# Attention mixing followed by a top-2 routed mixture-of-experts feed-forward layer

A Trainium2 kernel in raw Bass, and a series of changes to it. Each change is traced through the code, then its result is given.

The kernel runs in two stages, with one hand-written instruction stream for each engine and semaphores between them. `run_units` walks over NU units of four 128-token tiles in a software pipeline: PE transposes, projects and attends into fixed PSUM banks, ACT normalises and exponentiates, DVE does the statistics, the residual sums and the choice of two experts, and Pool scatters token rows into `sorted_rows`. A matmul over `seen` then counts the rows of each expert, and DVE turns the counts into tables such as `slot_row`. `run_slots` walks over NS row tiles in a ring of 16 `xs` buffers that SP loads from `sorted_rows`, and the engines apply each tile's expert and scale each row of the result by its weight. Counters raised for each unit or slot order the writers and readers of each buffer and bank.

## The inputs

The reference program's inputs, by name, type and shape:

~~~text
x: float32 [16, 16, 16, 128]
L0_conv_Wq: float32 [128, 64]
L0_conv_bq: float32 [64]
L0_conv_Wk: float32 [128, 64]
L0_conv_bk: float32 [64]
L0_conv_Wv: float32 [128, 64]
L0_conv_bv: float32 [64]
L0_conv_Wr: float32 [64, 128]
L0_conv_br: float32 [128]
L0_ffn_Wg: float32 [128, 8]
L0_ffn_W1: float32 [8, 128, 384]
L0_ffn_W2: float32 [8, 384, 128]
L0_ffn_W3: float32 [8, 128, 384]
L0_ffn_b3: float32 [8, 384]
~~~

## The kernel

This version passes the check below. Parts that the changes do not touch are left out, as marked.

~~~python
from contextlib import ExitStack
import concourse.bass as bass
from concourse import mybir
F32 = mybir.dt.float32
F32R = mybir.dt.float32r
BF16 = mybir.dt.bfloat16
I32 = mybir.dt.int32
U32 = mybir.dt.uint32
ALU = mybir.AluOpType
ACT = mybir.ActivationFunctionType
AX = mybir.AxisListType
P = 128
LN_C_EPS = 1e-6
LN_T_EPS = 1e-5
def ds(start, size):
    return slice(start, start + size) if isinstance(start, int) else bass.ds(start, size)
class Step:
    def __init__(self, pair, offset):
        self.pair, self.offset = pair, offset
        self.par = offset % 2
        self.half = pair + offset // 2
        self.n = pair * 2 + offset
    def shift(self, k):
        return Step(self.pair, self.offset + k)
class Slot:
    def __init__(self, rnd, offset, ring, tiles):
        self.rnd, self.offset, self.size, self.tiles = rnd, offset, ring, tiles
        self.n = rnd * ring + offset
        self.par = offset % 2
        self.ring = offset % ring
        self.round = rnd + offset // ring
    def shift(self, k):
        return Slot(self.rnd, self.offset + k, self.size, self.tiles)
    def has(self, k):
        return not isinstance(self.n, int) or 0 <= self.n + k < self.tiles
def build(nc, x, Wq, bq, Wk, bk, Wv, bv, Wr, br, Wg, W1, W2, W3, b3, out):
    B, H, W, C = x.shape
    TOK = B * H * W
    NT = TOK // P
    DIM = Wq.shape[1]
    VDIM = Wk.shape[1]
    E, _, F = W1.shape
    TPU = 4
    NU = NT // TPU
    IMG = H * W
    K = 2
    KF = F // P
    REGION = TOK + P
    NS = (K * TOK + E * (P - 1)) // P
    SPARE = NS - K * TOK // P
    LOADED_FIRST = 3
    EARLY = 3
    ROW = P + 2
    RING = 16
    RESULTS = 8
    LAST_RING = 4
    FILLED_FIRST = 8
    DEST, WEIGHT = P, P + 1
    assert IMG == 2 * P and C == P and 2 * DIM == P and 2 * VDIM == P and NU % 2 == 0
    assert E == NU and LOADED_FIRST == EARLY < E
    x_tok = x.rearrange("b h w c -> (b h w) c").rearrange("(b p s) c -> p b (s c)", p=P, s=2)
    out_tok = out.rearrange("b h w c -> (b h w) c").rearrange("(b p s) c -> p b (s c)", p=P, s=2)
    sorted_rows = nc.dram_tensor("sorted_rows", [E * REGION + SPARE * P, ROW], F32)
    result_rows = nc.dram_tensor("result_rows", [K * TOK + (E + SPARE) * P, P], F32)
    with ExitStack() as ctx:
        def sb(name, shape, dt=F32):
            return ctx.enter_context(nc.sbuf_tensor(name, shape, dt))
        def sem(name):
            return ctx.enter_context(nc.semaphore(name))
        bank = [ctx.enter_context(nc.psum_tensor(f"bank{i}", [P, 512], F32)) for i in range(8)]
# ... lines 71 to 81 left out
        pad_rows = sb("pad_rows", [P, E + SPARE, ROW])
        wkv = sb("wkv", [P, P])
        bkv = sb("bkv", [P, 1])
        wq = sb("wq", [P, DIM])
        bq_col = sb("bq_col", [DIM, 1])
        wr = sb("wr", [DIM, C])
        br_all = sb("br_all", [P, C])
        wq_t = sb("wq_t", [DIM, C])
        wqr = sb("wqr", [P, C])
        bq_wide = sb("bq_wide", [DIM, P])
        bqr = sb("bqr", [P, C])
        wg = sb("wg", [P, E])
        w_all = sb("w_all", [P, E, 3, F])
# ... lines 95 to 141 left out
        slot_e = sb("slot_e", [1, NS])
        slot_first = sb("slot_first", [1, NS])
        slot_in = sb("slot_in", [1, NS])
        slot_base = sb("slot_base", [1, NS])
        slot_row = sb("slot_row", [1, NS], I32)
        slot_expert = sb("slot_expert", [1, NS], I32)
        filled_up = sb("filled_up", [1, RING], I32)
        filled_i = sb("filled_i", [1, RING], I32)
        filled_f = sb("filled_f", [1, RING])
        is_filled = sb("is_filled", [1, RING])
        rows_needed = sb("rows_needed", [1, RING], I32)
        ring_up = sb("ring_up", [1, RING])
        ring_upi = sb("ring_upi", [1, RING], I32)
        before_last = sb("before_last", [1, RING], I32)
        ring_tiles = sb("ring_tiles", [1, RING], I32)
        first_half = sb("first_half", [1, RING], I32)
        xs = [sb(f"xs{i}", [P, ROW]) for i in range(RING)]
        xs_hi = [sb(f"xs_hi{i}", [P, P], F32R) for i in range(2)]
# ... lines 160 to 164 left out
        UC = TPU * C
# ... lines 166 to 185 left out
        wqr_sb = sem("wqr_sb")
        x_in = [sem(f"x_in{i}") for i in range(2)]
        var_ready = sem("var_ready")
        rough_ready = sem("rough_ready")
        shift_ready = sem("shift_ready")
        proj_in = sem("proj_in")
        br_added = sem("br_added")
        inv_ready = sem("inv_ready")
        xn_ready = sem("xn_ready")
        xnt_ps = sem("xnt_ps")
        xnt_sb = sem("xnt_sb")
        kv_ps = sem("kv_ps")
        kv_bias = sem("kv_bias")
# ... lines 199 to 236 left out
        half_table = sem("half_table")
        waited_sp = sem("waited_sp")
        pads_in = sem("pads_in")
        xs_in = [sem(f"xs_in{i}") for i in range(RING)]
# ... lines 241 to 257 left out
        res_ready = sem("res_ready")
        out_done = sem("out_done")
        POOL_CONSTS = 8
        RANK = TPU * E
        EXPERT_LOADS = 16 * (2 + KF)
        SCATTERS = K * TPU
        ROWS_FILLED = 16 * SCATTERS * (NU // 2 - 1)
        ROWS_ALL = 16 * SCATTERS * (NU // 2)
        block = ctx.enter_context(nc.Block())
        def at_least(eng, semaphore, value):
            if not (isinstance(value, int) and value <= 0):
                eng.wait_ge(semaphore, value)
        def wait_in_front(eng, own, *waits):
            for semaphore, value in waits:
                eng.wait_ge(semaphore, value)
            eng.sem_inc(own, 1)
        def exists(u):
            return 0 <= u.n < NU
        def has_norms(m):
            return 0 <= m.n < NU + 3
        def mean_var_read(n):
            return [] if isinstance(n, int) and n <= 0 else [(shift_ready, n)]
        def wait_norms(eng, m):
            if exists(m.shift(-1)):
                eng.wait_ge(xn_ready, m.n)
            else:
                at_least(eng, tn_ready, m.n - 3)
        def run_units(iteration):
            for i in range(-3, NU + 2):
                iteration(Step(0, i))
        def run_slots(eng, head, tail, before, load=None):
            before(Slot(0, 0, RING, NS))
            rounds = (NS - 1) // RING
# ... lines 291 to 306 left out
        def pad_region(eng, e):
            n_rows = eng.value_load(count_i[0:1, e:e + 1], min_val=0, max_val=TOK)
            eng.dma_start(sorted_rows[ds(n_rows + e * REGION, P), :], pad_rows[:, e, :]).then_inc(pads_in, 16)
# ... lines 310 to 318 left out
        def _(sp):
            def load_x(u):
                at_least(sp, x_in[u.par], u.half * 16)
                sp.dma_start(x_all[:, ds(u.n * TPU, TPU), :].rearrange("p (b s) c -> p b (s c)", s=2),
                             x_tok[:, ds(u.n * 2, 2), :]).then_inc(x_in[u.par], 16)
# ... lines 324 to 327 left out
            for u in range(1, 4):
                load_x(Step(0, u))
            def load_experts_of(first, last, done):
                sp.dma_start(w_all[:, first:last, 0, :], W1[first:last].rearrange("e c f -> c e f")).then_inc(done, 16)
                sp.dma_start(w_all[:, first:last, 1, :], W3[first:last].rearrange("e c f -> c e f")).then_inc(done, 16)
                for k in range(KF):
                    sp.dma_start(w_all[:, first:last, 2, k * C:(k + 1) * C],
                                 W2[first:last, k * P:(k + 1) * P, :].rearrange("e p d -> p e d")).then_inc(done, 16)
            load_experts_of(0, LOADED_FIRST, early_in)
            for u in range(4, NU):
                load_x(Step(0, u))
            load_experts_of(LOADED_FIRST, E, late_in)
            sp.dma_start(b3_all[:].rearrange("p e f -> p (e f)"),
                         b3.rearrange("e f -> (e f)").partition_broadcast(P)).then_inc(b3_in, 16)
            sp.wait_ge(pool_consts, POOL_CONSTS)
            for i in range(SPARE):
                first = E * REGION + i * P
                sp.dma_start(sorted_rows[first:first + P, :], pad_rows[:, E + i, :]).then_inc(pads_in, 16)
            def free_rows(u):
                sp.wait_ge(scattered[u.par], u.half * (16 * SCATTERS) + 16 * SCATTERS)
                sp.sem_inc(rows_free, 1)
            sp.sem_inc(rows_free, 2)
# ... lines 350 to 356 left out
            def load_rows(q, b):
                s = q * RING + b
                at_least(sp, y_out[b], q * 16)
                first = sp.value_load(slot_row[0:1, ds(s, 1)], min_val=0, max_val=E * REGION + (SPARE - 1) * P)
                if isinstance(s, int) and s == 0:
                    sp.wait_ge(pads_in, 16 * (E + SPARE))
                    sp.wait_ge(scattered[0], 16 * SCATTERS * (NU // 2))
                if isinstance(s, int) and s < FILLED_FIRST:
                    rows = sp.value_load(rows_needed[0:1, s:s + 1], min_val=ROWS_FILLED, max_val=ROWS_ALL)
                    wait_in_front(sp, waited_sp, (scattered[1], rows))
                elif isinstance(s, int) and s == FILLED_FIRST:
                    sp.wait_ge(scattered[1], ROWS_ALL)
                sp.dma_start(xs[b][:], sorted_rows[ds(first, P), :]).then_inc(xs_in[b], 16)
            for b in range(RING):
                load_rows(0, b)
            with sp.Fori(1, NS // RING) as q:
                for b in range(RING):
                    load_rows(q, b)
            for b in range(NS % RING):
                load_rows(NS // RING, b)
            def load_results(u, k):
                at_least(sp, y_in[u.ring][k], u.round * 16)
                src = result_rows[ds(u.n * TPU * P + k * TOK, TPU * P), :]
                sp.dma_start(both[:, ds((u.n * K + k) * UC, UC)].rearrange("p (b m) -> p b m", b=2),
                             src.rearrange("(b p s) c -> p b (s c)", p=P, s=2)).then_inc(y_in[u.ring][k], 16)
            def load_half(k):
                for o in range(LAST_RING):
                    load_results(Slot(0, o, LAST_RING, NU), k)
                with sp.Fori(1, NU // LAST_RING) as q:
                    for o in range(LAST_RING):
                        load_results(Slot(q, o, LAST_RING, NU), k)
            sp.wait_ge(half_table, 1)
            for b in range(RING):
                count = sp.value_load(first_half[0:1, b:b + 1], min_val=16, max_val=16 * ((NS + RING - 1) // RING))
                wait_in_front(sp, waited_sp, (y_out[b], count))
            load_half(0)
            for b in range(RING):
# ... lines 394 to 396 left out
        def _(pe):
            def transpose_wq():
                pe.wait_ge(proj_in, 16 * 3)
                nc.tensor.transpose(bank[4][0:DIM, 0:P], wq[:], ident[:]).then_inc(wq_t_ps, 1)
            def weights_product():
                pe.wait_ge(wq_t_sb, 1)
                nc.tensor.matmul(bank[5][:, 0:C], wq_t[:], wr[:], start=True, stop=True).then_inc(wqr_ps, 1)
                pe.wait_ge(bq_wide_ready, 1)
                nc.tensor.matmul(bank[5][:, C:2 * C], bq_wide[:], wr[:], start=True, stop=True).then_inc(wqr_ps, 1)
            def transpose_xn(u):
                pe.wait_ge(xn_ready, u.n + 1)
                at_least(pe, xnt_sb, u.n)
                for t in range(TPU):
                    last = nc.tensor.transpose(bank[0][:, t * P:(t + 1) * P], xn[u.par][:, t, :], ident[:])
                last.then_inc(xnt_ps, 1)
            def project_kv(u):
                pe.wait_ge(xnt_sb, u.n + 1)
                at_least(pe, exp_done, u.n)
                nc.tensor.matmul(bank[1][:], wkv[:], xn_t[:], start=True, stop=True).then_inc(kv_ps, 1)
            def transpose_probs(u):
                wait_in_front(pe, waited_pe, (probs_ready, u.n + 1), *([(pk_sb, u.n)] if exists(u.shift(-1)) else []))
                for t in range(TPU):
                    last = nc.tensor.transpose(bank[2][:, t * VDIM:(t + 1) * VDIM],
                                               probs[u.par][0:VDIM, t // 2, (t % 2) * P:(t % 2 + 1) * P],
                                               ident[0:VDIM, 0:VDIM])
                last.then_inc(pk_ps, 1)
            def weigh_tokens(u):
                pe.wait_ge(pk_sb, u.n + 1)
                at_least(pe, mix_sb, u.n)
                for m in range(2):
                    for s in range(2):
                        last = nc.tensor.matmul(bank[3][:, m * VDIM:(m + 1) * VDIM], xn[u.par][:, 2 * m + s, :],
                                                pk[:, 2 * m + s, :], start=(s == 0), stop=(s == 1))
                last.then_inc(xk_ps, 1)
            def mix_channels(u):
                pe.wait_ge(xk_sb, u.n + 1)
                at_least(pe, wqr_sb, 2)
                for m in range(2):
                    last = nc.tensor.matmul(bank[3][VDIM:P, P + m * C:P + (m + 1) * C],
                                            xk[:, m * VDIM:(m + 1) * VDIM], wqr[:], start=True, stop=True)
                last.then_inc(mix_ps, 1)
            def attend(u):
                pe.wait_ge(mix_sb, u.n + 1)
                at_least(pe, x1_ready, u.n)
                for t in range(TPU):
                    m, s = t // 2, t % 2
                    o = bank[4][:, t * C:(t + 1) * C]
                    last = nc.tensor.matmul(o, probs[u.par][VDIM:P, m, s * P:(s + 1) * P],
                                            mix[VDIM:P, m * C:(m + 1) * C], start=True, stop=True)
                last.then_inc(attn_ps, 1)
            def transpose_tn(u):
                pe.wait_ge(tn_ready, u.n + 1)
                at_least(pe, tnt_sb, u.n)
                for t in range(TPU):
                    last = nc.tensor.transpose(bank[5][:, t * P:(t + 1) * P], row_buf[u.par][:, t, 0, 0:C], ident[:])
                last.then_inc(tnt_ps, 1)
            def route(u):
                pe.wait_ge(tnt_sb, u.n + 1)
                at_least(pe, rows_ready, u.n)
                for t in range(TPU):
                    last = nc.tensor.matmul(bank[6][:, t * E:(t + 1) * E], tn_t[:, t * P:(t + 1) * P], wg[:],
                                            start=True, stop=True)
                last.then_inc(logits_ps, 1)
            def count_rows(o, done):
                nc.tensor.matmul(o, all_ones[:], seen[:], start=True, stop=True).then_inc(done, 1)
            def rank(u):
                pe.wait_ge(member_ready, u.n + 1)
                o = bank[6][:, RANK:RANK + TPU * E]
                nc.tensor.matmul(o, earlier[:], member[:].rearrange("p t e -> p (t e)"),
                                 start=True, stop=False)
                nc.tensor.matmul(o.rearrange("p (t e) -> p t e", e=E), all_ones[:],
                                 seen[:].unsqueeze(1).broadcast_to([P, TPU, E]), start=False, stop=False)
                for t in range(TPU - 1):
                    rest = TPU - 1 - t
                    last = nc.tensor.matmul(o[:, (t + 1) * E:TPU * E].rearrange("p (t e) -> p t e", e=E), all_ones[:],
                                            member[:, t:t + 1, :].broadcast_to([P, rest, E]),
                                            start=False, stop=(rest == 1))
                last.then_inc(rank_ps, 1)
            def keep_busy(n, o=bank[7]):
                for _ in range(n):
                    nc.tensor.matmul(o[:].rearrange("p (a b) -> p a b", a=4), all_ones[:],
                                     all_ones[:].unsqueeze(1).broadcast_to([P, 4, P]), start=True, stop=True)
            def iteration(i):
                later, new, old, rated = i.shift(2), i.shift(1), i.shift(-1), i.shift(-2)
                if exists(i):
                    transpose_probs(i)
                if exists(rated):
                    if rated.n == NU - 1:
                        pe.wait_ge(rows_ready, NU - 1)
                        count_rows(bank[7][:, E:2 * E], counts_ps)
                    rank(rated)
                if exists(i):
                    weigh_tokens(i)
                    mix_channels(i)
                if exists(new):
                    project_kv(new)
                if exists(i):
                    attend(i)
                if exists(old):
                    transpose_tn(old)
                if i.n == -2:
                    transpose_wq()
                if exists(later):
                    transpose_xn(later)
                if i.n == -2:
                    weights_product()
                if exists(old):
                    route(old)
                if i.n in (-1, 0):
                    keep_busy(8)
            pe.wait_ge(dve_consts, 2)
            keep_busy(10)
            pe.wait_ge(pool_consts, POOL_CONSTS)
            pe.wait_ge(kv_in, 16 * 4)
            run_units(iteration)
            pe.wait_ge(rows_ready, NU)
            count_rows(bank[7][:, 0:E], counts_ps)
            keep_busy(24, bank[0])
            pe.wait_ge(table_ready, 1)
            pe.wait_ge(early_lo_ready, EARLY)
            pe.wait_ge(w_lo_ready, E - EARLY)
            def transpose_rows(s):
                at_least(pe, xs_lo_ready, s.n)
                pe.wait_ge(xs_in[s.ring], 16 * s.round + 16)
                nc.tensor.transpose(bank[0][:, 0:P], xs[s.ring][:, 0:P], ident[:]).then_inc(xst_ps, 1)
            def up(s, e):
                if not s.has(1):
                    pe.wait_ge(xs_lo_ready, s.n + 1)
                for j in range(2):
# ... lines 526 to 528 left out
                    nc.tensor.matmul(o, xs_lo[s.par][:], w[0], start=False, stop=False)
                    nc.tensor.matmul(o, xs_hi[s.par][:], w[1], start=False, stop=True).then_inc((h_ps, g_ps)[j], 1)
            def transpose_act(s):
                pe.wait_ge(act_ready, s.n + 1)
                for k in range(KF):
                    last = nc.tensor.transpose(bank[5 + s.par][:, k * P:(k + 1) * P],
                                               act_rows[s.par][:, k * P:(k + 1) * P], ident[:])
                last.then_inc(actt_ps, 1)
# ... lines 537 to 549 left out
            def head(s):
                if s.has(1):
                    transpose_rows(s.shift(1))
                if s.has(0):
                    up(s, experts[s.offset])
            def tail(s):
                if s.has(-1):
                    transpose_act(s.shift(-1))
                if s.has(-2):
                    down(s.shift(-2), experts[s.offset - 2])
            run_slots(pe, head, tail, transpose_rows,
                      lambda s: load_experts(s, experts, mybir.EngineType.PE))
        @block.scalar
        def _(act):
            for dst, src in ((wq[:], Wq), (wr[:], Wr), (bq_col[:], bq.unsqueeze(1))):
                act.dma_start(dst, src).then_inc(proj_in, 16)
            for dst, src in ((br_all[:], br.partition_broadcast(P)), (wg[:], Wg)):
                act.dma_start(dst, src).then_inc(small_in, 16)
            nc.scalar.preload_act_table_set("natural_log_exp_and_others")
            def copy_wq():
                act.wait_ge(wq_t_ps, 1)
                nc.scalar.activation(wq_t[:], bank[4][0:DIM, 0:P], ACT.Copy).then_inc(wq_t_sb, 1)
            def copy_products():
                act.wait_ge(wqr_ps, 2)
                nc.scalar.activation(wqr[:], bank[5][:, 0:C], ACT.Copy).then_inc(wqr_sb, 1)
                nc.scalar.activation(bqr[:], bank[5][:, C:2 * C], ACT.Copy).then_inc(wqr_sb, 1)
            def normalise_x(u):
                act.wait_ge(shift_ready, u.n + 1)
                at_least(act, xk_ps, u.n - 1)
                for t in range(TPU):
                    last = nc.scalar.activation(xn[u.par][:, t, :],
                                                x_all[:, ds(u.n * TPU + t, 1), :].rearrange("p a c -> p (a c)"),
                                                ACT.Identity, bias=shift[:, 0, t:t + 1], scale=rstd[:, 0, t:t + 1])
                last.then_inc(xn_ready, 1)
            def copy_xnt(u):
                act.wait_ge(xnt_ps, u.n + 1)
                at_least(act, kv_ps, u.n)
                nc.scalar.activation(xn_t[:], bank[0][:], ACT.Copy).then_inc(xnt_sb, 1)
            def exp_kv(u):
                act.wait_ge(kv_bias, u.n + 1)
# ... lines 590 to 601 left out
            def copy_pk(u):
                act.wait_ge(pk_ps, u.n + 1)
                at_least(act, xk_ps, u.n)
                nc.scalar.activation(pk[:], bank[2][:, 0:TPU * VDIM].rearrange("p (t v) -> p t v", t=TPU),
                                     ACT.Copy).then_inc(pk_sb, 1)
            def copy_xk(u):
                act.wait_ge(xk_ps, u.n + 1)
                at_least(act, mix_ps, u.n)
                nc.scalar.activation(xk[:], bank[3][:, 0:P], ACT.Copy).then_inc(xk_sb, 1)
# ... lines 611 to 619 left out
            def copy_tnt(u):
                act.wait_ge(tnt_ps, u.n + 1)
                at_least(act, logits_ps, u.n)
                nc.scalar.activation(tn_t[:], bank[5][:], ACT.Copy).then_inc(tnt_sb, 1)
            def round_weights(u):
                act.wait_ge(late_in, EXPERT_LOADS)
                nc.scalar.activation(w_up[:, ds(u.n, 1), :, 0, :].rearrange("p a j f -> p (a j) f"),
                                     w_all[:, ds(u.n, 1), 0:2, :].rearrange("p a j f -> p (a j) f"),
                                     ACT.Copy).then_inc(w_hi_ready, 1)
                nc.scalar.activation(w_down[:, ds(u.n, 1), :, 0, :].rearrange("p a k c -> p (a k) c"),
                                     w_all[:, ds(u.n, 1), 2, :].rearrange("p a (k c) -> p (a k) c", k=KF),
                                     ACT.Copy).then_inc(w_hi_ready, 1)
            def rough_rstd(m):
                act.wait_ge(var_ready, m.n + 1)
                at_least(act, shift_ready, m.n)
                nc.scalar.activation(log_var[:], var_eps[:], ACT.Ln).then_inc(log_steps, 1)
                act.wait_ge(log_steps, m.n + 1)
                nc.scalar.activation(rough[:], log_var[:], ACT.Exp, scale=-0.5).then_inc(rough_ready, 1)
            def exp_gap(u):
                act.wait_ge(gap_ready, u.n + 1)
                nc.scalar.activation(gap_exp[:], gap[:], ACT.Exp).then_inc(gap_exp_ready, 1)
            def iteration(i):
                later, new, old = i.shift(2), i.shift(1), i.shift(-1)
                if has_norms(later):
                    rough_rstd(later)
                if exists(i):
                    copy_pk(i)
                if exists(new):
                    copy_xnt(new)
                if i.n == -1:
                    copy_products()
                if exists(i):
                    copy_xk(i)
                if exists(old):
                    normalise_t(old)
                if exists(later):
                    normalise_x(later)
                if i.n == -2:
                    copy_wq()
                if exists(new):
                    exp_kv(new)
                if exists(old):
                    copy_tnt(old)
                if exists(new):
                    normalise_probs(new)
                if exists(old):
                    exp_gap(old)
                if 0 <= i.n < E - EARLY:
                    round_weights(i.shift(EARLY))
            run_units(iteration)
            act.wait_ge(count_ready, 1)
            for e in range(1, E, 2):
                pad_region(act, e)
            act.wait_ge(rows_ready, NU)
            nc.scalar.activation(warm[:], gap_exp[0:1, 0:1], ACT.Silu)
            def copy_rows_t(s):
                act.wait_ge(xst_ps, s.n + 1)
                at_least(act, g_ps, s.n - 1)
                at_least(act, xs_lo_ready, s.n - 1)
                nc.scalar.activation(xs_hi[s.par][:], bank[0][:, 0:P], ACT.Copy).then_inc(xs_hi_ready, 1)
            def silu(s):
                act.wait_ge(h_ps, s.n + 1)
                at_least(act, act_ready, s.n - 1)
                nc.scalar.activation(silu_h[s.par][:], bank[1 + s.par][:, 0:F], ACT.Silu).then_inc(silu_ready, 1)
            def copy_act_t(s):
                act.wait_ge(actt_ps, s.n + 1)
                at_least(act, y_ps, s.n - 1)
                nc.scalar.activation(act_hi[s.par][:], bank[5 + s.par][:, 0:F], ACT.Copy).then_inc(act_hi_ready, 1)
            def scale_result(s):
                act.wait_ge(y_ps, s.n + 1)
                at_least(act, y_sum, s.n - 1)
                nc.scalar.activation(y_parts[s.par][:].rearrange("p a c -> p (a c)"),
                                     bank[7][:, 0:2 * C], ACT.Copy,
                                     scale=xs[s.ring][:, WEIGHT:WEIGHT + 1]).then_inc(y_sb, 1)
            def head(s):
                if s.has(1):
                    copy_rows_t(s.shift(1))
                if s.has(0):
                    silu(s)
            def tail(s):
                if s.has(-1):
                    copy_act_t(s.shift(-1))
                if s.has(-2):
                    scale_result(s.shift(-2))
            run_slots(act, head, tail, copy_rows_t)
            def store(u):
                act.wait_ge(res_ready, u.n + 1)
                act.dma_start(out_tok[:, ds(u.n * 2, 2), :],
                              both[:, ds((u.n * K + 1) * UC, UC)].rearrange("p (b m) -> p b m", b=2)
                              ).then_inc(out_done, 16)
# ... lines 710 to 714 left out
        def _(dve):
# ... lines 716 to 725 left out
            def after(ins, semaphore, value):
                ins.then_inc(semaphore, 1)
                dve.wait_ge(semaphore, value)
            def stats_of_x(u):
                wait_in_front(dve, waited_dve, (x_in[u.par], u.half * 16 + 16))
                for t in range(TPU):
                    last = nc.vector.bn_stats(stats[:, 0, t, :],
                                              x_all[:, ds(u.n * TPU + t, 1), :].rearrange("p a c -> p (a c)"))
                last.then_inc(bn_c_steps, 1)
                wait_in_front(dve, waited_dve, (bn_c_steps, u.n * 2 + 1), *mean_var_read(u.n))
                for t in range(TPU):
                    last = nc.vector.bn_aggr(mean_var[:, 0, t, :], stats[:, 0, t, :])
                last.then_inc(bn_c_steps, 1)
            def stats_of_x1(u):
                wait_in_front(dve, waited_dve, (x1_ready, u.n + 1))
                for t in range(TPU):
                    last = nc.vector.bn_stats(stats[:, 1, t, :],
# ... lines 743 to 748 left out
            def add_eps(m):
# ... lines 750 to 752 left out
                at_least(dve, bn_t_steps, (m.n - 2) * 2)
                nc.vector.tensor_tensor(var_eps[:], mean_var[:, :, :, 1], eps[:], ALU.add).then_inc(var_ready, 1)
            def find_shift(m):
                dve.wait_ge(rough_ready, m.n + 1)
# ... lines 757 to 759 left out
                      newton_steps, m.n * 3 + 2)
                wait_norms(dve, m)
                after(nc.vector.scalar_tensor_tensor(out=rstd[:], in0=newton[1][:], scalar=1.5, in1=rough[:],
                                                     op0=ALU.add, op1=ALU.mult), newton_steps, m.n * 3 + 3)
                nc.vector.scalar_tensor_tensor(out=shift[:], in0=mean_var[:, :, :, 0], scalar=-1.0, in1=rstd[:],
                                               op0=ALU.mult, op1=ALU.mult).then_inc(shift_ready, 1)
            def add_br(u):
                if u.n == 0:
                    dve.wait_ge(small_in, 16 * 2)
                dve.wait_ge(xn_ready, u.n + 1)
                x = x_all[:, ds(u.n * TPU, TPU), :]
                nc.vector.tensor_tensor(x, x, br_all[:].unsqueeze(1).broadcast_to([P, TPU, C]),
                                        ALU.add).then_inc(br_added, 1)
            def add_mix_bias(u):
                dve.wait_ge(mix_ps, u.n + 1)
                at_least(dve, attn_ps, u.n)
                nc.vector.tensor_tensor(mix[VDIM:P, :].rearrange("p (m c) -> p m c", m=2),
                                        bank[3][VDIM:P, P:P + 2 * C].rearrange("p (m c) -> p m c", m=2),
                                        bqr[VDIM:P, :].unsqueeze(1).broadcast_to([VDIM, 2, C]),
                                        ALU.add).then_inc(mix_sb, 1)
            def max_kv(u):
                dve.wait_ge(kv_ps, u.n + 1)
                after(nc.vector.tensor_reduce(neg_max[:], bank[1][:].rearrange("p (m n) -> p m n", m=2), AX.X,
                                              ALU.max, negate=True), max_steps, u.n + 1)
                nc.vector.tensor_scalar(exp_bias[:], neg_max[:], bkv[:, 0:1], bkv[:, 0:1],
                                        ALU.subtract, ALU.add).then_inc(kv_bias, 1)
            def invert_sums(u):
                dve.wait_ge(exp_done, u.n + 1)
                at_least(dve, probs_ready, u.n)
                nc.vector.reciprocal(inv_sum[:], exp_sum[:]).then_inc(inv_ready, 1)
            def add_x(u):
                dve.wait_ge(br_added, u.n + 1)
                dve.wait_ge(attn_ps, u.n + 1)
                nc.vector.tensor_tensor(x1_all[:, ds(u.n * TPU, TPU), :],
                                        bank[4][:].rearrange("p (t c) -> p t c", t=TPU),
                                        x1_all[:, ds(u.n * TPU, TPU), :], ALU.add).then_inc(x1_ready, 1)
            def choose_pair(u):
                wait_in_front(dve, waited_dve, (logits_ps, u.n + 1))
                for t in range(TPU):
                    last = nc.vector.max(top[:, t, :], bank[6][:, t * E:(t + 1) * E])
                after(last, pick_steps, u.n * 3 + 1)
                nc.vector.tensor_tensor(gap[:], top[:, :, 1], top[:, :, 0], ALU.subtract).then_inc(gap_ready, 1)
            def choose_experts(u):
                for t in range(TPU):
# ... lines 804 to 806 left out
                after(nc.vector.tensor_tensor(
                    chosen[:], iota_e[:].unsqueeze(1).unsqueeze(1).broadcast_to([P, K, TPU, E]),
                    top_idx[:, :, 0:K].rearrange("p t k -> p k t").unsqueeze(3).broadcast_to([P, K, TPU, E]),
                    ALU.is_equal), pick_steps, u.n * 3 + 3)
                nc.vector.tensor_tensor(member[:], chosen[:, 0], chosen[:, 1], ALU.add).then_inc(member_ready, 1)
            def split_weights(u):
                done = (u.n - EARLY) * 2
                dve.wait_ge(w_hi_ready, done + 1)
                nc.vector.tensor_tensor(w_up[:, ds(u.n, 1), :, 1, :].rearrange("p a j f -> p (a j) f"),
                                        w_all[:, ds(u.n, 1), 0:2, :].rearrange("p a j f -> p (a j) f"),
                                        w_up[:].bitcast(F32)[:, ds(u.n, 1), :, 0, :].rearrange("p a j f -> p (a j) f"),
                                        ALU.subtract)
                dve.wait_ge(w_hi_ready, done + 2)
                nc.vector.tensor_tensor(w_down[:, ds(u.n, 1), :, 1, :].rearrange("p a k c -> p (a k) c"),
                                        w_all[:, ds(u.n, 1), 2, :].rearrange("p a (k c) -> p (a k) c", k=KF),
                                        w_down[:].bitcast(F32)[:, ds(u.n, 1), :, 0, :].rearrange("p a k c -> p (a k) c"),
                                        ALU.subtract).then_inc(w_lo_ready, 1)
            def weigh_and_place(u):
                rows_i = row_buf[u.par][:].bitcast(I32)
# ... lines 826 to 842 left out
                with nc.allow_low_precision("whole numbers below 2^24, and sums of up to four ones"):
                    nc.vector.tensor_reduce(position[u.par][:], place_of[:], AX.X, ALU.add)
                    after(nc.vector.tensor_reduce(member_sum[:], member[:].rearrange("p t e -> p e t"), AX.X, ALU.add),
                          place_steps, u.n * 3 + 3)
                nc.vector.tensor_tensor(seen[:], seen[:], member_sum[:], ALU.add).then_inc(rows_ready, 1)
            def iteration(i):
                later, new, old, rated = i.shift(2), i.shift(1), i.shift(-1), i.shift(-2)
                if exists(rated):
                    weigh_and_place(rated)
                if has_norms(later):
                    find_shift(later)
                if i.n == -2:
                    dve.wait_ge(proj_in, 16 * 3)
                    nc.vector.tensor_copy(bq_wide[:], bq_col[:].broadcast_to([DIM, P])).then_inc(bq_wide_ready, 1)
                    dve.wait_ge(kv_in, 16 * 4)
                if exists(i.shift(3)):
                    stats_of_x(i.shift(3))
                if exists(i):
                    add_br(i)
                    add_mix_bias(i)
                if exists(new):
                    max_kv(new)
                if exists(i):
                    add_x(i)
                if exists(new):
                    invert_sums(new)
                if exists(i):
                    stats_of_x1(i)
                if has_norms(i.shift(3)):
                    add_eps(i.shift(3))
                if exists(old):
                    choose_pair(old)
                    choose_experts(old)
                if 0 < i.n <= E - EARLY:
                    split_weights(i.shift(EARLY - 1))
            run_units(iteration)
            chain = [0]
            def link(ins):
                chain[0] += 1
                after(ins, table_steps, chain[0])
            dve.wait_ge(counts_ps, 2)
            nc.vector.tensor_copy(count_i[:], bank[7][0:1, 0:E]).then_inc(count_ready, 1)
            nc.vector.tensor_copy(filled_up[:], bank[7][0:1, E:E + 1].broadcast_to([1, RING]))
            link(nc.vector.tensor_scalar(count_up[:], bank[7][0:1, 0:E], float(P - 1), None, ALU.add))
            link(nc.vector.tensor_single_scalar(filled_i[:], filled_up[:], P.bit_length() - 1, ALU.arith_shift_right))
            nc.vector.tensor_copy(filled_f[:], filled_i[:])
            link(nc.vector.tensor_single_scalar(tiles_i[:], count_up[:], P.bit_length() - 1, ALU.arith_shift_right))
            link(nc.vector.tensor_copy(tiles_f[:], tiles_i[:]))
            run = tiles_f
            for i in range(E.bit_length() - 1):
                d = 1 << i
                nc.vector.tensor_copy(ends[i][:, 0:d], run[:, 0:d])
# ... lines 895 to 898 left out
            nc.vector.tensor_reduce(slot_e[:], past[:], AX.X, ALU.add)
            link(nc.vector.tensor_tensor(past_tiles[:], past[:], tiles_f[:].unsqueeze(1).broadcast_to([1, NS, E]),
                                         ALU.mult))
            nc.vector.tensor_scalar(slot_expert[:], slot_e[:], float(E - 1), None, ALU.min)
            link(nc.vector.tensor_reduce(slot_first[:], past_tiles[:], AX.X, ALU.add))
            link(nc.vector.tensor_tensor(slot_in[:], iota_s[:], slot_first[:], ALU.subtract))
            nc.vector.tensor_tensor(is_filled[:], iota_s[:, 0:RING], filled_f[:], ALU.is_lt)
            link(nc.vector.tensor_scalar(slot_base[:], slot_e[:], float(REGION), None, ALU.mult))
            link(nc.vector.tensor_scalar(rows_needed[:], is_filled[:], -float(ROWS_ALL - ROWS_FILLED), float(ROWS_ALL),
                                         ALU.mult, ALU.add))
            nc.vector.scalar_tensor_tensor(out=slot_row[:], in0=slot_in[:], scalar=float(P), in1=slot_base[:],
                                           op0=ALU.mult, op1=ALU.add).then_inc(table_ready, 1)
            link(nc.vector.tensor_tensor(before_last[:], ring_up[:], run[:, E - 2:E - 1].broadcast_to([1, RING]), ALU.add))
            link(nc.vector.tensor_single_scalar(ring_tiles[:], before_last[:], RING.bit_length() - 1,
                                                ALU.arith_shift_right))
            nc.vector.tensor_scalar(first_half[:], ring_tiles[:], 1.0, 16.0, ALU.max, ALU.mult).then_inc(half_table, 1)
            dve.wait_ge(table_ready, 1)
            dve.wait_ge(b3_in, 16)
            def add_b3(s, e):
                dve.wait_ge(g_ps, s.n + 1)
                nc.vector.tensor_tensor(gate[s.par][:], bank[3 + s.par][:, 0:F],
                                        b3_all[:, ds(e, 1), :].rearrange("p a f -> p (a f)"),
                                        ALU.add).then_inc(gate_ready, 1)
            def gated(s):
                dve.wait_ge(gate_ready, s.n + 1)
                dve.wait_ge(silu_ready, s.n + 1)
                at_least(dve, actt_ps, s.n - 1)
                nc.vector.tensor_tensor(act_rows[s.par][:], silu_h[s.par][:], gate[s.par][:],
                                        ALU.mult).then_inc(act_ready, 1)
            def split_rows(s):
                dve.wait_ge(xs_hi_ready, s.n + 1)
                at_least(dve, g_ps, s.n - 1)
                nc.vector.tensor_tensor(xs_lo[s.par][:], bank[0][:, 0:P], xs_hi[s.par][:].bitcast(F32),
                                        ALU.subtract).then_inc(xs_lo_ready, 1)
            def split_act(s):
                dve.wait_ge(act_hi_ready, s.n + 1)
                at_least(dve, y_ps, s.n - 1)
                nc.vector.tensor_tensor(act_lo[s.par][:], bank[5 + s.par][:, 0:F], act_hi[s.par][:].bitcast(F32),
                                        ALU.subtract).then_inc(act_lo_ready, 1)
            dve_experts = {}
            def head(s):
# ... lines 940 to 944 left out
            def tail(s):
                if s.has(-1):
                    split_act(s.shift(-1))
# ... lines 948 to 987 left out
            def iteration(i):
                if exists(i.shift(-2)):
                    scatter_rows(i.shift(-2))
            pool.wait_ge(dve_consts, 1)
            def round_early(e):
                nc.gpsimd.tensor_copy(w_up[:, e, :, 0, :], w_all[:, e, 0:2, :])
                nc.gpsimd.tensor_copy(w_down[:, e, :, 0, :],
                                      w_all[:, e, 2, :].rearrange("p (k c) -> p k c", k=KF)).then_inc(early_hi_ready, 1)
# ... lines 996 to 1021 left out
            def step(s):
                if s.has(1):
                    sum_result(s.shift(1))
                scatter_result(s)
# ... lines 1026 to 1034 left out
INPUTS = ("x", "L0_conv_Wq", "L0_conv_bq", "L0_conv_Wk", "L0_conv_bk", "L0_conv_Wv", "L0_conv_bv", "L0_conv_Wr",
          "L0_conv_br", "L0_ffn_Wg", "L0_ffn_W1", "L0_ffn_W2", "L0_ffn_W3", "L0_ffn_b3")
def kernel(**inputs):
# ... lines 1038 to 1042 left out
    for name in INPUTS:
        a = np.ascontiguousarray(inputs[name])
        arrays[f"{name}_dram"] = a
        args.append(nc.dram_tensor(f"{name}_dram", a.shape, mybir.dt.from_np(a.dtype), kind="ExternalInput").ap())
    out = nc.dram_tensor("out_dram", inputs["x"].shape, F32, kind="ExternalOutput").ap()
# ... lines 1048 to 1051 left out
~~~

## The check

Each version is built for the chip and then run in the instruction-level simulator with its race detector on. The run must end, and the outputs must be finite and agree with the reference within bounds. A version can fail by a data race (a PSUM bank conflict among them), a semaphore race, a deadlock, NaN or inf, wrong values, a read of memory that it has not written, or a refusal by the build. The simulator fills memory that was never written with NaN and refuses most reads of bytes that still belong to an earlier tile.

## Change 1, to the kernel above

~~~diff
--- before.py
+++ after.py
@@ -85,7 +85,12 @@
         wq = sb("wq", [P, DIM])
         bq_col = sb("bq_col", [DIM, 1])
         wr = sb("wr", [DIM, C])
-        br_all = sb("br_all", [P, C])
+        br_row = sb("br_row", [2, C])
+        br_hi = sb("br_hi", [2, C], F32R)
+        br_lo = sb("br_lo", [2, C], F32R)
+        br_first = sb("br_first", [2, C])
+        br_parts = sb("br_parts", [2, C], F32R)
+        ones_row = sb("ones_row", [2, P], F32R)
         wq_t = sb("wq_t", [DIM, C])
         wqr = sb("wqr", [P, C])
         bq_wide = sb("bq_wide", [DIM, P])
@@ -189,7 +194,9 @@
         rough_ready = sem("rough_ready")
         shift_ready = sem("shift_ready")
         proj_in = sem("proj_in")
-        br_added = sem("br_added")
+        br_hi_ready = sem("br_hi_ready")
+        br_ready = sem("br_ready")
+        br_steps = sem("br_steps")
         inv_ready = sem("inv_ready")
         xn_ready = sem("xn_ready")
         xnt_ps = sem("xnt_ps")
@@ -435,14 +442,18 @@
                     last = nc.tensor.matmul(bank[3][VDIM:P, P + m * C:P + (m + 1) * C],
                                             xk[:, m * VDIM:(m + 1) * VDIM], wqr[:], start=True, stop=True)
                 last.then_inc(mix_ps, 1)
+            def spread_br(u):
+                at_least(pe, x1_ready, u.n)
+                pe.wait_ge(br_ready, 1)
+                nc.tensor.matmul(bank[4][:].rearrange("p (t c) -> p t c", t=TPU), ones_row[:],
+                                 br_parts[:].unsqueeze(1).broadcast_to([2, TPU, C]), start=True, stop=False)
             def attend(u):
                 pe.wait_ge(mix_sb, u.n + 1)
-                at_least(pe, x1_ready, u.n)
                 for t in range(TPU):
                     m, s = t // 2, t % 2
                     o = bank[4][:, t * C:(t + 1) * C]
                     last = nc.tensor.matmul(o, probs[u.par][VDIM:P, m, s * P:(s + 1) * P],
-                                            mix[VDIM:P, m * C:(m + 1) * C], start=True, stop=True)
+                                            mix[VDIM:P, m * C:(m + 1) * C], start=False, stop=(t == TPU - 1))
                 last.then_inc(attn_ps, 1)
             def transpose_tn(u):
                 pe.wait_ge(tn_ready, u.n + 1)
@@ -480,6 +491,7 @@
                 later, new, old, rated = i.shift(2), i.shift(1), i.shift(-1), i.shift(-2)
                 if exists(i):
                     transpose_probs(i)
+                    spread_br(i)
                 if exists(rated):
                     if rated.n == NU - 1:
                         pe.wait_ge(rows_ready, NU - 1)
@@ -563,7 +575,7 @@
         def _(act):
             for dst, src in ((wq[:], Wq), (wr[:], Wr), (bq_col[:], bq.unsqueeze(1))):
                 act.dma_start(dst, src).then_inc(proj_in, 16)
-            for dst, src in ((br_all[:], br.partition_broadcast(P)), (wg[:], Wg)):
+            for dst, src in ((br_row[:], br.partition_broadcast(2)), (wg[:], Wg)):
                 act.dma_start(dst, src).then_inc(small_in, 16)
             nc.scalar.preload_act_table_set("natural_log_exp_and_others")
             def copy_wq():
@@ -763,13 +775,13 @@
                                                      op0=ALU.add, op1=ALU.mult), newton_steps, m.n * 3 + 3)
                 nc.vector.scalar_tensor_tensor(out=shift[:], in0=mean_var[:, :, :, 0], scalar=-1.0, in1=rstd[:],
                                                op0=ALU.mult, op1=ALU.mult).then_inc(shift_ready, 1)
-            def add_br(u):
-                if u.n == 0:
-                    dve.wait_ge(small_in, 16 * 2)
-                dve.wait_ge(xn_ready, u.n + 1)
-                x = x_all[:, ds(u.n * TPU, TPU), :]
-                nc.vector.tensor_tensor(x, x, br_all[:].unsqueeze(1).broadcast_to([P, TPU, C]),
-                                        ALU.add).then_inc(br_added, 1)
+            def split_br():
+                dve.wait_ge(br_hi_ready, 1)
+                nc.vector.tensor_tensor(br_lo[:], br_row[:], br_hi[:].bitcast(F32), ALU.subtract)
+                after(nc.vector.tensor_scalar(br_first[:], br_hi[:].bitcast(F32), ident[0:2, 0:1], None, ALU.mult),
+                      br_steps, 1)
+                nc.vector.scalar_tensor_tensor(out=br_parts[:], in0=br_lo[:].bitcast(F32), scalar=ident[0:2, 1:2],
+                                               in1=br_first[:], op0=ALU.mult, op1=ALU.add).then_inc(br_ready, 1)
             def add_mix_bias(u):
                 dve.wait_ge(mix_ps, u.n + 1)
                 at_least(dve, attn_ps, u.n)
@@ -788,7 +800,6 @@
                 at_least(dve, probs_ready, u.n)
                 nc.vector.reciprocal(inv_sum[:], exp_sum[:]).then_inc(inv_ready, 1)
             def add_x(u):
-                dve.wait_ge(br_added, u.n + 1)
                 dve.wait_ge(attn_ps, u.n + 1)
                 nc.vector.tensor_tensor(x1_all[:, ds(u.n * TPU, TPU), :],
                                         bank[4][:].rearrange("p (t c) -> p t c", t=TPU),
@@ -858,10 +869,11 @@
                 if exists(i.shift(3)):
                     stats_of_x(i.shift(3))
                 if exists(i):
-                    add_br(i)
                     add_mix_bias(i)
                 if exists(new):
                     max_kv(new)
+                if i.n == -1:
+                    split_br()
                 if exists(i):
                     add_x(i)
                 if exists(new):
~~~

The change drops the vector add of br to x and has the PE spread br into bank[4] ahead of attend, whose matmuls then accumulate. Two things are to be checked: whether br_hi and ones_row are written, and br_hi_ready raised, before split_br and spread_br depend on them, and whether attend's matmuls with start=False add to what spread_br put in bank[4].

`br_hi`, `ones_row` and `br_hi_ready` are names that this diff introduces, so only its own lines can use them. In them `br_hi` and `ones_row` are declared and then only read, by `split_br` and `spread_br`. `br_hi_ready` is declared and waited for in `dve.wait_ge(br_hi_ready, 1)`; no `then_inc` names it, so it stays 0.

DVE meets that wait in iteration -1, behind `max_kv(0)`, and its queue is in order. The write of `br_parts`, which raises `br_ready`, stands behind it, as do `invert_sums(0)` and `add_x(0)`. PE cannot leave iteration 0, because `spread_br(0)` holds `pe.wait_ge(br_ready, 1)`. DVE waits for a count that nothing raises, and PE cannot pass a wait for one that only DVE raises.

In `bank[4]`, `spread_br` covers 4 * 128 = 512 fp32 columns with `start=True`, so `attend` would add to them, but neither is issued. The unwritten `br_hi` and `ones_row` are a second fault; both reads stand behind these waits, so the deadlock is met first.

Verdict: it deadlocks.

Result: the version deadlocked.

~~~text
DeadlockException: Deadlock detected!
simulate(): machine quiescent with 11 timeline(s) still parked — deadlock:
  The program has branches, so an instruction said to be still to come may never run.
  Core 0: DVE is stuck at I-5377 (TensorTensor, kernel.py:780): br_hi_ready (Sem121) is 0 and must be >= 1. Nothing found on this core adds to it.
  Core 0: PE is stuck at I-1206 (EventSemaphore, just before kernel.py:426): probs_ready (Sem131) is 0 and must be >= 1. ACT I-4330 (Activation, kernel.py:611) would add 1, but comes 1 instruction after I-4329, where ACT is stuck; 7 more instructions would add to it.
[cut]
~~~

## Change 2, to the kernel above

~~~diff
--- before.py
+++ after.py
@@ -788,7 +788,6 @@
                 at_least(dve, probs_ready, u.n)
                 nc.vector.reciprocal(inv_sum[:], exp_sum[:]).then_inc(inv_ready, 1)
             def add_x(u):
-                dve.wait_ge(br_added, u.n + 1)
                 dve.wait_ge(attn_ps, u.n + 1)
                 nc.vector.tensor_tensor(x1_all[:, ds(u.n * TPU, TPU), :],
                                         bank[4][:].rearrange("p (t c) -> p t c", t=TPU),
~~~

The change removes the wait on br_added from add_x, which keeps its wait on attn_ps. Two things are to be checked: whether attn_ps can reach u.n + 1 only after add_br(u) has finished writing x_all, and whether stats_of_x1 and later readers see x1_all only after both additions are in it.

DVE's `iteration` issues `add_br(i)`, `add_mix_bias(i)`, `max_kv(new)` where that unit exists, and then `add_x(i)`. `add_mix_bias(u)` raises `mix_sb` by 1 on completion, once per unit. PE's `attend(u)` begins with `pe.wait_ge(mix_sb, u.n + 1)`, and its last matmul raises `attn_ps`. So `attn_ps` at u + 1 needs a completed vector instruction that was queued behind `add_br(u)` on a strict FIFO. The Trainium skill's page "VectorE: DVE Perf Modes" says that one intervening vector operation removes the stale read between two operations of that engine; here it is the wait on `attn_ps` that covers `add_br(u)`. The sum with br is in place when `add_x(u)` reads it.

`add_x(u)` adds `bank[4]` to unit u's rows in one `tensor_tensor`, which itself raises `x1_ready`. `stats_of_x1(u)` waits for `(x1_ready, u.n + 1)`, and with one increment per unit only `add_x(u)` meets that, so what it reads holds both additions. `add_br` keeps its own waits on `small_in` and `xn_ready`, so `normalise_x(u)` still reads `x_all` before br is added.

Verdict: it passes the check.

Result: the version passed the check.

## Change 3, on top of change 2

~~~diff
--- before.py
+++ after.py
@@ -85,7 +85,12 @@
         wq = sb("wq", [P, DIM])
         bq_col = sb("bq_col", [DIM, 1])
         wr = sb("wr", [DIM, C])
-        br_all = sb("br_all", [P, C])
+        br_row = sb("br_row", [2, C])
+        br_hi = sb("br_hi", [2, C], F32R)
+        br_lo = sb("br_lo", [2, C], F32R)
+        br_first = sb("br_first", [2, C])
+        br_parts = sb("br_parts", [2, C], F32R)
+        ones_row = sb("ones_row", [2, P], F32R)
         wq_t = sb("wq_t", [DIM, C])
         wqr = sb("wqr", [P, C])
         bq_wide = sb("bq_wide", [DIM, P])
@@ -189,7 +194,9 @@
         rough_ready = sem("rough_ready")
         shift_ready = sem("shift_ready")
         proj_in = sem("proj_in")
-        br_added = sem("br_added")
+        br_hi_ready = sem("br_hi_ready")
+        br_ready = sem("br_ready")
+        br_steps = sem("br_steps")
         inv_ready = sem("inv_ready")
         xn_ready = sem("xn_ready")
         xnt_ps = sem("xnt_ps")
@@ -435,14 +442,18 @@
                     last = nc.tensor.matmul(bank[3][VDIM:P, P + m * C:P + (m + 1) * C],
                                             xk[:, m * VDIM:(m + 1) * VDIM], wqr[:], start=True, stop=True)
                 last.then_inc(mix_ps, 1)
+            def spread_br(u):
+                at_least(pe, x1_ready, u.n)
+                pe.wait_ge(br_ready, 1)
+                nc.tensor.matmul(bank[4][:].rearrange("p (t c) -> p t c", t=TPU), ones_row[:],
+                                 br_parts[:].unsqueeze(1).broadcast_to([2, TPU, C]), start=True, stop=False)
             def attend(u):
                 pe.wait_ge(mix_sb, u.n + 1)
-                at_least(pe, x1_ready, u.n)
                 for t in range(TPU):
                     m, s = t // 2, t % 2
                     o = bank[4][:, t * C:(t + 1) * C]
                     last = nc.tensor.matmul(o, probs[u.par][VDIM:P, m, s * P:(s + 1) * P],
-                                            mix[VDIM:P, m * C:(m + 1) * C], start=True, stop=True)
+                                            mix[VDIM:P, m * C:(m + 1) * C], start=False, stop=(t == TPU - 1))
                 last.then_inc(attn_ps, 1)
             def transpose_tn(u):
                 pe.wait_ge(tn_ready, u.n + 1)
@@ -480,6 +491,7 @@
                 later, new, old, rated = i.shift(2), i.shift(1), i.shift(-1), i.shift(-2)
                 if exists(i):
                     transpose_probs(i)
+                    spread_br(i)
                 if exists(rated):
                     if rated.n == NU - 1:
                         pe.wait_ge(rows_ready, NU - 1)
@@ -563,7 +575,7 @@
         def _(act):
             for dst, src in ((wq[:], Wq), (wr[:], Wr), (bq_col[:], bq.unsqueeze(1))):
                 act.dma_start(dst, src).then_inc(proj_in, 16)
-            for dst, src in ((br_all[:], br.partition_broadcast(P)), (wg[:], Wg)):
+            for dst, src in ((br_row[:], br.partition_broadcast(2)), (wg[:], Wg)):
                 act.dma_start(dst, src).then_inc(small_in, 16)
             nc.scalar.preload_act_table_set("natural_log_exp_and_others")
             def copy_wq():
@@ -573,6 +585,11 @@
                 act.wait_ge(wqr_ps, 2)
                 nc.scalar.activation(wqr[:], bank[5][:, 0:C], ACT.Copy).then_inc(wqr_sb, 1)
                 nc.scalar.activation(bqr[:], bank[5][:, C:2 * C], ACT.Copy).then_inc(wqr_sb, 1)
+            def round_br():
+                act.wait_ge(small_in, 16 * 2)
+                act.wait_ge(dve_consts, 2)
+                nc.scalar.activation(ones_row[:], all_ones[0:2, :], ACT.Copy)
+                nc.scalar.activation(br_hi[:], br_row[:], ACT.Copy).then_inc(br_hi_ready, 1)
             def normalise_x(u):
                 act.wait_ge(shift_ready, u.n + 1)
                 at_least(act, xk_ps, u.n - 1)
@@ -648,6 +665,7 @@
                     copy_xnt(new)
                 if i.n == -1:
                     copy_products()
+                    round_br()
                 if exists(i):
                     copy_xk(i)
                 if exists(old):
@@ -763,13 +781,13 @@
                                                      op0=ALU.add, op1=ALU.mult), newton_steps, m.n * 3 + 3)
                 nc.vector.scalar_tensor_tensor(out=shift[:], in0=mean_var[:, :, :, 0], scalar=-1.0, in1=rstd[:],
                                                op0=ALU.mult, op1=ALU.mult).then_inc(shift_ready, 1)
-            def add_br(u):
-                if u.n == 0:
-                    dve.wait_ge(small_in, 16 * 2)
-                dve.wait_ge(xn_ready, u.n + 1)
-                x = x_all[:, ds(u.n * TPU, TPU), :]
-                nc.vector.tensor_tensor(x, x, br_all[:].unsqueeze(1).broadcast_to([P, TPU, C]),
-                                        ALU.add).then_inc(br_added, 1)
+            def split_br():
+                dve.wait_ge(br_hi_ready, 1)
+                nc.vector.tensor_tensor(br_lo[:], br_row[:], br_hi[:].bitcast(F32), ALU.subtract)
+                after(nc.vector.tensor_scalar(br_first[:], br_hi[:].bitcast(F32), ident[0:2, 0:1], None, ALU.mult),
+                      br_steps, 1)
+                nc.vector.scalar_tensor_tensor(out=br_parts[:], in0=br_lo[:].bitcast(F32), scalar=ident[0:2, 1:2],
+                                               in1=br_first[:], op0=ALU.mult, op1=ALU.add).then_inc(br_ready, 1)
             def add_mix_bias(u):
                 dve.wait_ge(mix_ps, u.n + 1)
                 at_least(dve, attn_ps, u.n)
@@ -857,10 +875,11 @@
                 if exists(i.shift(3)):
                     stats_of_x(i.shift(3))
                 if exists(i):
-                    add_br(i)
                     add_mix_bias(i)
                 if exists(new):
                     max_kv(new)
+                if i.n == -1:
+                    split_br()
                 if exists(i):
                     add_x(i)
                 if exists(new):
~~~

The change replaces the vector add of br with a PE matmul of br's rounded parts into bank[4], on which attend accumulates. Two things are to be checked: whether attend's start=False matmuls add to spread_br's values, written only after add_x read the previous unit, and whether normalise_x(u) has read x_all before add_x(u) writes those rows, without add_br's xn_ready wait.

`spread_br(u)` writes 128 partitions and 4 * 128 = 512 fp32 columns, all 2 KiB of `bank[4]`, with `start=True, stop=False`. Between it and `attend(u)` PE writes only banks 1, 3 and 6. The Trainium skill's page "PSUM — Partial Sum Buffer" says that a matmul without the first flag adds where the written bit is set, so the four `attend` matmuls add to br. `ident` selects `br_hi` for row 0 of `br_parts` and `br_lo` for row 1, and `ones_row` sums them. `at_least(pe, x1_ready, u.n)` now stands in `spread_br`, and `x1_ready` reaches u only when `add_x(u - 1)` has read the bank.

`normalise_x(u)` raises `xn_ready` to u + 1 with its last activation. PE waits for that in `transpose_xn(u)`, two iterations ahead of `attend(u)`, whose last matmul raises the `attn_ps` that `add_x(u)` awaits. ACT's read of `x_all` is therefore over. `round_br` waits for `small_in` at 32 on the way to `br_ready`, so `wg` is also loaded ahead of `route(0)` in iteration 1.

Verdict: it passes the check.

Result: the version passed the check.
